# Layer-1 edge loop: double-buffered aggregation in PSUM and a deeper ring for the transposed one-hot matrices

A Trainium2 kernel in raw Bass, reviewed for correctness before it was run.

## The reference

~~~python
import numpy as np
import jax
import jax.numpy as jnp
def _softmax(x, axis=-1):
    return jax.nn.softmax(x, axis=axis)
def _gelu(x):
    return jax.nn.gelu(x, approximate=True)
def _silu(x):
    return jax.nn.silu(x)
def _sigmoid(x):
    return jax.nn.sigmoid(x)
def _layernorm(x, axis=-1, eps=1e-05):
    m = jnp.mean(x, axis=axis, keepdims=True)
    v = jnp.var(x, axis=axis, keepdims=True)
    return (x - m) / jnp.sqrt(v + eps)
def _scatter_add(tgt, idx, src, axis=0):
    return tgt.at[idx].add(src)
def _segment_sum(src, seg, n):
    return jax.ops.segment_sum(src, seg, n)
kernel_name = 'mk_gnn_preln_d2_gnn_r32_00f11a'
def setup_inputs(seed: int=0):
    np.random.seed(seed)
    _w = jnp.asarray
    def _rec_inputs():
        import jax
        import jax.numpy as jnp
        _gk = jax.random.key(seed)
        x = -8.776e-05 + 1 * jax.random.normal(jax.random.fold_in(_gk, 1), (3125, 256), jnp.float32)
        _s = jax.random.randint(jax.random.fold_in(_gk, 2), (25000,), 0, 3125, jnp.int32)
        _d = jax.random.randint(jax.random.fold_in(_gk, 3), (25000,), 0, 3125, jnp.int32)
        _loop = jnp.arange(3125, dtype=jnp.int32)
        src = jnp.concatenate([_s, _d, _loop])
        dst = jnp.concatenate([_d, _s, _loop])
        _o = jnp.argsort(dst, stable=True)
        src = src[_o]
        dst = dst[_o]
        edge_attr_64 = jax.random.uniform(jax.random.fold_in(_gk, 12), (53125, 64), jnp.float32, 0.0, 1)
        edge_weight = jax.random.uniform(jax.random.fold_in(_gk, 14), (53125,), jnp.float32, 0.0, 0.999995)
        return (x, src, dst, edge_attr_64, edge_weight)
    x, src, dst, edge_attr_64, edge_weight = _rec_inputs()
    def _L0_gnn_setup():
        import jax, jax.numpy as jnp
        import numpy as np
        N = 625
        E = 7500
        H = 256
        NH = 8
        HD = H // NH
        NRBF = 64
        EPS = 1e-05
        key = jax.random.key(seed)
        ks = jax.random.split(key, 20)
        s = 0.05
        return {'x': jax.random.normal(ks[0], (N, H), jnp.float32), 'edge_index': jax.random.randint(ks[1], (2, E), 0, N, dtype=jnp.int64), 'rbf': jax.random.uniform(ks[2], (E, NRBF), jnp.float32), 'cutoff': jax.random.uniform(ks[3], (E,), jnp.float32), 'w1': jax.random.normal(ks[4], (NRBF, H), jnp.float32) * s, 'b1': jnp.zeros((H,), jnp.float32), 'w2': jax.random.normal(ks[5], (H, H), jnp.float32) * s, 'b2': jnp.zeros((H,), jnp.float32), 'ln_w': jnp.ones((H,), jnp.float32), 'ln_b': jnp.zeros((H,), jnp.float32), 'wq': jax.random.normal(ks[6], (H, H), jnp.float32) * s, 'bq': jnp.zeros((H,), jnp.float32), 'wk': jax.random.normal(ks[7], (H, H), jnp.float32) * s, 'bk': jnp.zeros((H,), jnp.float32), 'wv': jax.random.normal(ks[8], (H, H), jnp.float32) * s, 'bv': jnp.zeros((H,), jnp.float32), 'wo': jax.random.normal(ks[9], (H, H), jnp.float32) * s, 'bo': jnp.zeros((H,), jnp.float32), 'gate': jnp.array([0.1], jnp.float32)}
    _L0_gnn_all = _L0_gnn_setup()
    _L0_gnn_in = {k: v for k, v in _L0_gnn_all.items() if k in ('w1', 'b1', 'w2', 'b2', 'ln_w', 'ln_b', 'wq', 'bq', 'wk', 'bk', 'wv', 'bv', 'wo', 'bo', 'gate')}
    del _L0_gnn_all
    def _L1_gnn_setup():
        import jax, jax.numpy as jnp
        import numpy as np
        N_NODES = 3125
        N_EDGES = 50000
        IN_FEATS = 256
        OUT_FEATS = 64
        NHEAD = 4
        ALPHA = 0.2
        key = jax.random.key(seed)
        k1, k2, k3, k4, k5, k6 = jax.random.split(key, 6)
        stdv_w = np.sqrt(6.0 / (IN_FEATS + OUT_FEATS * NHEAD))
        stdv_a = np.sqrt(6.0 / (NHEAD + OUT_FEATS))
        return {'x': jax.random.normal(k1, (N_NODES, IN_FEATS), dtype=jnp.float32), 'W': jax.random.uniform(k2, (IN_FEATS, OUT_FEATS * NHEAD), minval=-stdv_w, maxval=stdv_w, dtype=jnp.float32), 'a_l': jax.random.uniform(k3, (1, NHEAD, OUT_FEATS), minval=-stdv_a, maxval=stdv_a, dtype=jnp.float32), 'a_r': jax.random.uniform(k4, (1, NHEAD, OUT_FEATS), minval=-stdv_a, maxval=stdv_a, dtype=jnp.float32), 'row': jax.random.randint(k5, (N_EDGES,), 0, N_NODES, dtype=jnp.int32), 'col': jax.random.randint(k6, (N_EDGES,), 0, N_NODES, dtype=jnp.int32)}
    _L1_gnn_all = _L1_gnn_setup()
    _L1_gnn_in = {k: v for k, v in _L1_gnn_all.items() if k in ('W', 'a_l', 'a_r')}
    del _L1_gnn_all
    return {'x': x, 'src': src, 'dst': dst, 'edge_attr_64': edge_attr_64, 'edge_weight': edge_weight, 'L0_gnn_w1': _L0_gnn_in['w1'], 'L0_gnn_b1': _L0_gnn_in['b1'], 'L0_gnn_w2': _L0_gnn_in['w2'], 'L0_gnn_b2': _L0_gnn_in['b2'], 'L0_gnn_ln_w': _L0_gnn_in['ln_w'], 'L0_gnn_ln_b': _L0_gnn_in['ln_b'], 'L0_gnn_wq': _L0_gnn_in['wq'], 'L0_gnn_bq': _L0_gnn_in['bq'], 'L0_gnn_wk': _L0_gnn_in['wk'], 'L0_gnn_bk': _L0_gnn_in['bk'], 'L0_gnn_wv': _L0_gnn_in['wv'], 'L0_gnn_bv': _L0_gnn_in['bv'], 'L0_gnn_wo': _L0_gnn_in['wo'], 'L0_gnn_bo': _L0_gnn_in['bo'], 'L0_gnn_gate': _L0_gnn_in['gate'], 'L1_gnn_W': _L1_gnn_in['W'], 'L1_gnn_a_l': _L1_gnn_in['a_l'], 'L1_gnn_a_r': _L1_gnn_in['a_r']}
def reference(x, src, dst, edge_attr_64, edge_weight, L0_gnn_w1, L0_gnn_b1, L0_gnn_w2, L0_gnn_b2, L0_gnn_ln_w, L0_gnn_ln_b, L0_gnn_wq, L0_gnn_bq, L0_gnn_wk, L0_gnn_bk, L0_gnn_wv, L0_gnn_bv, L0_gnn_wo, L0_gnn_bo, L0_gnn_gate, L1_gnn_W, L1_gnn_a_l, L1_gnn_a_r):
    import jax
    import jax.numpy as jnp
    def _L0_gnn_ref(x, edge_index, rbf, cutoff, w1, b1, w2, b2, ln_w, ln_b, wq, bq, wk, bk, wv, bv, wo, bo, gate):
        import jax, jax.numpy as jnp
        import numpy as np
        N = 625
        E = 7500
        H = 256
        NH = 8
        HD = H // NH
        NRBF = 64
        EPS = 1e-05
        row, col = (edge_index[0], edge_index[1])
        n = x.shape[0]
        mu = jnp.mean(x, axis=-1, keepdims=True)
        var = jnp.mean((x - mu) ** 2, axis=-1, keepdims=True)
        xn = (x - mu) * jax.lax.rsqrt(var + EPS) * ln_w + ln_b
        w_phys = (jax.nn.silu(rbf @ w1 + b1) @ w2 + b2) * cutoff[:, None]
        msg_phys = xn[col] * w_phys
        Q = (xn @ wq + bq).reshape(n, NH, HD)
        K = (xn @ wk + bk).reshape(n, NH, HD)
        V = (xn @ wv + bv).reshape(n, NH, HD)
        q_e, k_e, v_e = (Q[row], K[col], V[col])
        scores = jnp.sum(q_e * k_e, axis=-1) / np.sqrt(HD)
        scores = scores * cutoff[:, None]
        attn = jax.nn.softmax(scores, axis=1)
        msg_attn = (attn[..., None] * v_e).reshape(-1, H)
        combined = msg_phys + gate * msg_attn
        aggr = jax.ops.segment_sum(combined, row, num_segments=n)
        return x + aggr @ wo + bo
    def _L1_gnn_ref(x, W, a_l, a_r, row, col):
        import jax, jax.numpy as jnp
        import numpy as np
        N_NODES = 3125
        N_EDGES = 50000
        IN_FEATS = 256
        OUT_FEATS = 64
        NHEAD = 4
        ALPHA = 0.2
        n = x.shape[0]
        h = (x @ W).reshape(n, NHEAD, OUT_FEATS)
        h = jnp.where(jnp.isnan(h), 0.0, h)
        h_l = (a_l * h).sum(-1)
        h_r = (a_r * h).sum(-1)
        e = h_l[row] + h_r[col]
        e = jnp.where(e > 0, e, ALPHA * e)
        m = jax.ops.segment_max(e, row, num_segments=n)
        m = jnp.where(jnp.isfinite(m), m, 0.0)
        ex = jnp.exp(e - m[row])
        denom = jax.ops.segment_sum(ex, row, num_segments=n)
        att = ex / (denom[row] + 1e-16)
        msg = att[:, :, None] * h[col]
        out = jax.ops.segment_sum(msg, row, num_segments=n)
        return out.reshape(n, NHEAD * OUT_FEATS)
    edge_index = jnp.stack([src, dst])
    h = jnp.maximum(_layernorm(x, axis=-1), 0.0)
    x = x + _L0_gnn_ref(h, edge_index, edge_attr_64, edge_weight, L0_gnn_w1, L0_gnn_b1, L0_gnn_w2, L0_gnn_b2, L0_gnn_ln_w, L0_gnn_ln_b, L0_gnn_wq, L0_gnn_bq, L0_gnn_wk, L0_gnn_bk, L0_gnn_wv, L0_gnn_bv, L0_gnn_wo, L0_gnn_bo, L0_gnn_gate)
    h = jnp.maximum(_layernorm(x, axis=-1), 0.0)
    x = x + _L1_gnn_ref(h, L1_gnn_W, L1_gnn_a_l, L1_gnn_a_r, src, dst)
    return x
_drawn_inputs = setup_inputs
def setup_inputs(seed=0):
    import zlib
    import numpy as np
    out = dict(_drawn_inputs(seed))
    spreads = {'L0_gnn_b1': (0.0, 0.1),
     'L0_gnn_b2': (0.0, 0.1),
     'L0_gnn_ln_w': (1.0, 0.2),
     'L0_gnn_ln_b': (0.0, 0.1),
     'L0_gnn_bq': (0.0, 2.0),
     'L0_gnn_bk': (0.0, 2.0),
     'L0_gnn_bv': (0.0, 0.741),
     'L0_gnn_bo': (0.0, 0.1)}
    factors = {'L0_gnn_wq': 6.764, 'L0_gnn_wk': 6.803}
    for name, (base, spread) in spreads.items():
        noise = np.random.default_rng([zlib.crc32(name.encode()), seed]).standard_normal(out[name].shape)
        drawn = base * np.exp(spread * noise) if base else spread * noise
        out[name] = jnp.asarray(drawn.astype(out[name].dtype))
    for name, factor in factors.items():
        out[name] = (out[name] * factor).astype(out[name].dtype)
    return out
~~~

## The kernel before

This version passed the check below.

Parts that the change does not touch are left out, as marked.

~~~python
from contextlib import ExitStack
import numpy as np
import concourse.bass as bass
from concourse import mybir
ALU = mybir.AluOpType
ACT = mybir.ActivationFunctionType
AX = mybir.AxisListType
DVE = mybir.EngineType.DVE
PE = mybir.EngineType.PE
ACT_ENGINE = mybir.EngineType.Activation
F32 = mybir.dt.float32
BF16 = mybir.dt.bfloat16
I32 = mybir.dt.int32
P = 128
EPS = 1e-5
BIG = 2.0 ** 100
NEW = 2.0 ** 110
FAR = 2.0 ** 120
SLOPE = 0.2
TINY = 1e-16
AHEAD = 2
class Step:
# ... lines 23 to 50 left out
def gnn_kernel(nc, x, src, dst, edge_attr_64, edge_weight, w1, b1, w2, b2, ln_w, ln_b, wq, bq, wk, bk,
               wv, bv, wo, bo, gate, W, a_l, a_r, out):
    N, H = x.shape
    E, RBF = edge_attr_64.shape
# ... lines 55 to 57 left out
    HE = HD1 + 1
    NT = -(-N // P)
    NLAST = N - (NT - 1) * P
    COLS = 16
    NBLK = -(-E // (P * COLS))
    CC = NBLK * COLS
    REST = E - (NBLK - 1) * P * COLS
    RP, RR = REST // COLS, REST % COLS
    QUADS = CC // 4
    GJ = 2
    GE = GJ * P
    NG = (E + NT * (GE - 1)) // GE
    NG = -(-NG // 4) * 4
    NS = NG * GE
    MINUSED = -(-E // GE)
    REC = H + 4
    KVX = 3 * H
    HR = NH1 * HE
    HP = HR + NH1
    ROW1 = HP + 3 * NH1 // 2
    SKIP = 65536.0
    BG = 4
    NB = NG // BG
    ME = BG + 1
    PARTS = 3 * NH1
    assert NS < SKIP and N < NT * P and QUADS % 8 == 0 and NT % 5 == 0 and NT % 4 == 1
    rec_dram = nc.dram_tensor("sorted_edges", [NS + NT * GE, REC], F32, kind="Internal").ap()
    kvx_dram = nc.dram_tensor("node_kvx", [N, KVX], F32, kind="Internal").ap()
    row1_dram = nc.dram_tensor("node_row1", [N, ROW1], F32, kind="Internal").ap()
    with ExitStack() as ctx:
        def sb(name, shape, dt=F32):
            return ctx.enter_context(nc.sbuf_tensor(name, shape, dt))
        def sem(name):
            return ctx.enter_context(nc.semaphore(name))
# ... lines 92 to 140 left out
        def carve(n):
            v = arena[:, at[0]:at[0] + n]
            at[0] += n
            assert at[0] <= arena_n, at[0]
            return v
        rbf = carve(2 * COLS * RBF).rearrange("p (s c n) -> p s c n", s=2, c=COLS)
# ... lines 147 to 149 left out
        carve(4 * 4 * REC)
        recA = work[:, NT * H:NT * H + 8 * 4 * REC].rearrange("p (s c n) -> p s c n", s=8, c=4)
        src_i = carve(CC).bitcast(I32)
        dst_i = carve(CC).bitcast(I32)
# ... lines 154 to 161 left out
        ended = carve(2 * NG).rearrange("p (s n) -> p s n", s=2)
        assert at[0] <= rows_at + 4 * 4 * REC
        at[0] = 0
        recB = carve(8 * GJ * REC).rearrange("p (s c n) -> p s c n", s=8, c=GJ)
        kvx_low = carve(4 * GJ * KVX).rearrange("p (s c n) -> p s c n", s=4, c=GJ)
        kvx_high = work[:, NT * H:NT * H + 4 * GJ * KVX].rearrange("p (s c n) -> p s c n", s=4, c=GJ)
        assert 4 * GJ * KVX <= NT * NH1 * HE
        prod = carve(GJ * H).rearrange("p (c n) -> p c n", c=GJ)
        msgP = carve(2 * GJ * H).rearrange("p (s c n) -> p s c n", s=2, c=GJ)
        msgA = carve(2 * GJ * H).rearrange("p (s c n) -> p s c n", s=2, c=GJ)
        at[0] = 0
        aT = carve(2 * H).rearrange("p (s c e) -> p s c e", s=2, c=2)
        h2 = carve(2 * H).rearrange("p (s n) -> p s n", s=2)
        isnan = carve(2 * H).bitcast(I32).rearrange("p (s n) -> p s n", s=2)
        zeros = carve(H)
        row1 = carve(4 * HR).rearrange("p (s n) -> p s n", s=4)
        hrp = carve(NT * (ROW1 - HR)).rearrange("p (t n) -> p t n", t=NT)
        hr_rest = carve(2 * NT * NH1).rearrange("p (s t n) -> p s t n", s=2, t=NT)
        hal = carve(2 * H).rearrange("p (s n) -> p s n", s=2)
        har = carve(2 * H).rearrange("p (s n) -> p s n", s=2)
        at[0] = 0
        row1_g = carve(16 * GJ * ROW1).rearrange("p (s c n) -> p s c n", s=16, c=GJ)
        msg1 = carve(2 * GJ * NH1 * HE).rearrange("p (s c n) -> p s c n", s=2, c=GJ)
        pen = carve(4 * GJ * P // 2).bitcast(BF16).rearrange("p (s n) -> p s n", s=4)
        hrT = carve(4 * GJ * P // 2).bitcast(BF16).rearrange("p (s n) -> p s n", s=4)
        gt_x, gt_y = (work[:, v:v + NB * ME].rearrange("p (b e) -> p b e", e=ME)
                      for v in (NT * (H + HR), NT * (H + HR) + NB * ME))
        apart = carve(NB * ME * ME).rearrange("p (b e f) -> p b e f", b=NB, e=ME)
        hq_flat = hq.rearrange("p t n -> p (t n)")
        oneh1 = hq_flat[:, 0:16 * GJ * P].rearrange("p (s c n) -> p s c n", s=16, c=GJ)
        onehT8 = hq_flat[:, 16 * GJ * P:24 * GJ * P].rearrange("p (s c n) -> p s c n", s=8, c=GJ)
        idxA = sb("idxA", [P, 8, 4], I32)
        idxB = sb("idxB", [P, 8, GJ], I32)
        srcB = sb("srcB", [P, 8, GJ])
        behind = NT * (H + NH1 * HE)
        oneh = work[:, behind:behind + 8 * GJ * P].rearrange("p (s c n) -> p s c n", s=8, c=GJ)
        behind += 8 * GJ * P
        onehT = work[:, behind:behind + 2 * GJ * P].rearrange("p (s c n) -> p s c n", s=2, c=GJ)
        away = sb("away", [P, 2, GJ, P])
        sc = sb("sc", [P, 2, GJ, NH0])
        smax = sb("smax", [P, 2, GJ])
        pe_ = sb("pe_", [P, 2, GJ, NH0])
        psum_ = sb("psum_", [P, 2, GJ])
        prec = sb("prec", [P, GJ])
        attn = sb("attn", [P, GJ, NH0])
        gmx = sb("gmx", [P, 2, NH1, ME])
        seen = sb("seen", [P, NH1, ME, ME])
        mfw = sb("mfw", [P, NH1, ME])
        zz = sb("zz", [P, BG + 1, NH1])
        hmx = sb("hmx", [P, 2, 2, BG + 1, NH1])
        mdiff = sb("mdiff", [P, 2, NH1])
        mscale = sb("mscale", [P, 2, NH1])
        ez = sb("ez", [P, BG * GJ, NH1])
        el = sb("el", [P, BG * GJ, NH1])
        es = sb("es", [P, BG * GJ, NH1])
        em = sb("em", [P, 2, BG * GJ, NH1])
        ew = sb("ew", [P, 2, BG * GJ, NH1])
        idxC = sb("idxC", [P, 4, BG, GJ], I32)
        srcC = sb("srcC", [P, 4, BG, GJ])
        selcol = sb("selcol", [P, NH1])
        sel = sb("sel", [P, NH1, P], BF16)
        ps = ctx.enter_context(nc.psum_tensor("ps", [P, 8, 512], F32))
        tr = (ps[:, 0, 0:2 * P], ps[:, 7, 0:2 * P])
        trh = (ps[0:PARTS, 0, 2 * P:4 * P], ps[0:PARTS, 7, 2 * P:4 * P])
        S = {}
        def s(name):
            if name not in S:
                S[name] = sem(name)
            return S[name]
        block = ctx.enter_context(nc.Block())
        def alone(eng):
            eng.sem_inc(s("waited_" + ("pool" if eng is nc.gpsimd else "dve")), 1)
        def tiles_of(eng, k, lag, count=8):
            _, values = nc.values_load_multi_w_load_instructions(
                gt_i[0:1, bass.ds(k * 8 + (16 - lag), count)], engines=(eng,), min_val=0, max_val=NT - 1,
                skip_runtime_bounds_check_because="the table's values are bounded by the minimum with NT - 1")
            return values
        def tiles16(eng, k, lag, half):
            _, values = nc.values_load_multi_w_load_instructions(
                gt_i[0:1, bass.ds(k * 16 + (16 - lag + 8 * half), 8)], engines=(eng,), min_val=0, max_val=NT - 1,
                skip_runtime_bounds_check_because="the table's values are bounded by the minimum with NT - 1")
            return values
        def rows_in(r):
            return s(f"kvx_in{r}") if r < 8 else s(f"scattered{r - 8}")
        def rows_base(r):
            return 32 * (NG // 8) if r < 8 else 16 * 4 * (QUADS // 8)
        def batch(st):
            return Step(st.k, st.u // BG, 16 // BG, NB)
        def heads_of(rows, st):
            return rows[:, st.slot(4), :].rearrange("p (h d) -> p h d", d=HE)[:, :, 0:HD1]
        def kvx_g(st):
            r = st.slot(8)
# ... lines 254 to 349 left out
        def _(pool):
# ... lines 351 to 364 left out
            def residual(st):
# ... lines 366 to 368 left out
                pool.tensor_tensor(xs[:, bass.ds(i, 1), :].rearrange("p a n -> p (a n)"),
                                   xs[:, bass.ds(i, 1), :].rearrange("p a n -> p (a n)"),
                                   hq[:, bass.ds(i, 1), :].rearrange("p a n -> p (a n)"), ALU.add).then_inc(
                                       s("xh"), 1)
            run(pool, NT, 5, 0, residual)
            pool.wait_ge(s("w_in"), 16 * 19)
            def affine(st):
# ... lines 376 to 381 left out
                alone(pool)
                pool.tensor_tensor(xn, xn, lnb_bc[:, :], ALU.add).then_inc(s("xn_ready"), 1)
            run(pool, NT, 4, 0, lambda st: affine(st) if st.real() else None)
            pool.wait_ge(s("pos_ready"), 1)
# ... lines 386 to 422 left out
            for r in range(4):
                pool.memset(row1[:, r, :].rearrange("p (h d) -> p h d", d=HE)[:, :, HD1:HE], 1.0).then_inc(
                    s("row1_fill"), 1)
            pool.memset(zeros, 0.0).then_inc(s("row1_fill"), 1)
# ... lines 427 to 438 left out
            def gather1(st):
                if not st.real():
                    return
                if st.u % BG == 0:
                    pool.wait_ge(s("idxC_ready"), batch(st).n + 1)
                if not st.first(16):
                    pool.wait_ge(s("msg1_ready"), st.n - 15)
                alone(pool)
                for j in range(GJ):
                    pool.indirect_dma_start(
                        row1_g[:, st.slot(16), j, :], None, row1_dram[:, :],
                        bass.IndirectOffsetOnAxis(ap=idxC[:, batch(st).slot(4), st.u % BG, j:j + 1], axis=0)).then_inc(
                            rows_in(st.slot(16)), 16)
            run(pool, NG, 16, 0, gather1)
        @block.scalar
        def _(act):
# ... lines 455 to 483 left out
            def mlp(st):
                if st.real():
                    if not st.first(8):
                        act.wait_ge(s(f"scattered{st.slot(8)}"), 64 * st.turn(8))
                    act.copy(idxA[:, st.slot(8), :], pos_i[:, bass.ds(st.n * 4, 4)]).then_inc(s("idxA_ready"), 1)
                c = st.back(2)
                st = st.back(1)
# ... lines 491 to 518 left out
            def layer0(f):
                if f.real():
                    r8 = f.slot(8)
                    act.wait_ge(s(f"rec_in{r8}"), 16 * f.turn(8) + 16)
                    if not f.first(8):
                        act.wait_ge(s(f"kvx_in{r8}"), 32 * f.turn(8))
                    act.copy(idxB[:, r8, :], recB[:, r8, :, H + 2]).then_inc(s("idxB_ready"), 1)
                    act.copy(srcB[:, r8, :], recB[:, r8, :, H + 1]).then_inc(s("srcB_ready"), 1)
                    act.copy(meta_s[:, bass.ds(f.n, 1), :, :].rearrange("p a c n -> p (a c) n"),
                             recB[:, r8, :, H + 1:H + 3]).then_inc(s("meta_s"), 1)
# ... lines 529 to 543 left out
                if c.real():
# ... lines 545 to 547 left out
                    r = c.slot(2)
                    act.copy(onehT[:, r, :, :], tr[r].rearrange("p (c e) -> p c e", c=GJ)).then_inc(s("onehT0"), 1)
                a = st.back(3)
                if a.real():
# ... lines 552 to 567 left out
            def node1(st):
# ... lines 569 to 575 left out
                if b.real():
                    act.wait_ge(s("h2_tr"), b.n + 1)
                    if not b.first(2):
                        act.wait_ge(s("w_mm"), b.n - 1)
                    act.copy(aT[:, b.slot(2), :, :], tr[b.slot(2)].rearrange(
                        "p (c e) -> p c e", c=2)).then_inc(s("h2T"), 1)
                c = st.back(2)
                if c.real():
                    act.wait_ge(s("w_mm"), c.n + 1)
                    if not c.first(4):
                        act.wait_ge(s(f"row1_out{c.slot(4)}"), 16 * c.turn(4))
                        act.wait_ge(s("hl_ready"), c.n - 3)
                    act.copy(heads_of(row1, c), ps[:, 1 + c.slot(2), 0:H].rearrange("p (h d) -> p h d", d=HD1)).then_inc(
                        s("h2c"), 1)
            run(act, NT, 4, 2, node1)
# ... lines 591 to 594 left out
            def indices(f):
                if not f.first(4):
                    act.wait_ge(s("hrT_mm"), BG * f.n - 3 * BG)
                m = meta_s[:, bass.ds(f.n * BG, BG), :, :]
                act.copy(idxC[:, f.slot(4), :, :], m[:, :, :, 1]).then_inc(s("idxC_ready"), 1)
                act.copy(srcC[:, f.slot(4), :, :], m[:, :, :, 0]).then_inc(s("srcC_ready"), 1)
            for i in range(2):
                indices(Step(0, i, 4, NB))
            def layer1(st):
                g, b = st.u % BG, batch(st)
                if g == 0:
                    f = b.back(-2)
                    if f.real():
                        indices(f)
                if st.real():
                    act.wait_ge(s("srcC_ready"), b.n + 1)
                    for j in range(GJ):
                        act.activation(away[:, st.slot(2), j, :], iota1[:, :], ACT.Abs,
                                       bias=srcC[:, b.slot(4), g, j:j + 1], scale=-1.0).then_inc(s("away1"), 1)
                    act.wait_ge(s("away1"), 2 * st.n + 2)
                    if not st.first(16):
                        act.wait_ge(s("agg1_ready"), st.n - 15)
                    act.activation(oneh1[:, st.slot(16), :, :], away[:, st.slot(2), :, :], ACT.Relu, bias=1.0,
                                   scale=-1.0).then_inc(s("oneh1"), 1)
                c = st.back(3)
                if c.real():
                    r = c.slot(2)
                    act.wait_ge(s("hrT_mm"), c.n + 1)
                    if not c.first(4):
                        act.wait_ge(s("hr_mm"), c.n - 3)
                    act.activation(pen[:, c.slot(4), :], tr[r], ACT.Copy, bias=-BIG, scale=BIG).then_inc(s("pen"), 1)
                    if not c.first(8):
                        act.wait_ge(s("hm_half"), 2 * batch(c).n - 2)
                    act.copy(onehT8[:, c.slot(8), :, :], tr[r].rearrange("p (c e) -> p c e", c=GJ)).then_inc(
                        s("onehT1"), 1)
                    act.copy(hrT[0:PARTS, c.slot(4), :], trh[r]).then_inc(s("hrT"), 1)
                if st.u % 8 == 0:
                    act_tiles[6] = tiles16(ACT_ENGINE, st.k, 6, st.u // 8)
                o = st.back(6)
                if o.real():
                    own, ob = hl[:, bass.ds(act_tiles[6][st.u % 8], 1), :], batch(o)
                    if o.u % BG == 0:
                        if not ob.first(2):
                            act.wait_ge(s("hm_half"), 2 * ob.n - 2)
                        act.copy(hmx[:, ob.slot(2), 0, 0:2, :], own.to_broadcast([P, 2, NH1])).then_inc(s("hl_set"), 1)
                    else:
                        act.copy(hmx[:, ob.slot(2), 0, 1 + o.u % BG, :], own.rearrange("p a n -> p (a n)")).then_inc(
                            s("hl_set"), 1)
                e = b.back(3)
                if g == 0 and e.real():
                    r = e.slot(2)
                    act.wait_ge(s("em"), e.n + 1)
                    if not e.first(2):
                        act.wait_ge(s("msg1_ready"), BG * e.n - BG)
                    act.activation(ew[:, r, :, :], em[:, r, :, :], ACT.Exp).then_inc(s("exp1"), 1)
                    act.wait_ge(s("mdiff"), e.n + 1)
                    if not e.first(2):
                        act.wait_ge(s("acc1_scaled"), e.n - 1)
# ... lines 653 to 655 left out
        def _(dve):
# ... lines 657 to 661 left out
            dve.wait_ge(s("iota"), 3)
            dve.tensor_scalar(ident[:, :], iota1[:, :], row_no[:, 0:1], None, ALU.is_equal).then_inc(s("ident"), 1)
            dve.tensor_scalar(ident_b[:, :], iota1[:, :], row_no[:, 0:1], None, ALU.is_equal).then_inc(s("ident"), 1)
            dve.tensor_scalar(upper[:, :], iota1[:, :], row_no[:, 0:1], None, ALU.is_gt).then_inc(s("ident"), 1)
            dve.wait_ge(s("ident"), 3)
            link(dve.reduce_sum(selcol[:, :], ident[:, 0:PARTS].rearrange("p (a h) -> p h a", h=NH1), axis=AX.X))
            dve.wait_ge(s("const"), 1)
            for h in range(NH1):
# ... lines 670 to 684 left out
            def rstds(n):
                dve.tensor_scalar(rstd[:, :], mv[:, :, 1], EPS, None, ALU.add).then_inc(s("var"), 1)
                dve.wait_ge(s("std"), n)
                link(dve.reciprocal(rstd[:, :], rstd[:, :]))
# ... lines 689 to 695 left out
            link(dve.tensor_single_scalar(part_i[:, :], src_i[:, :], P - 1, ALU.bitwise_and))
            dve.tensor_scalar(meta_in[:, :, 1], part_i[:, :], 1.0, None, ALU.add).then_inc(s("meta_in"), 1)
            dve.tensor_copy(meta_in[:, :, 2], dst_i[:, :]).then_inc(s("meta_in"), 1)
            dve.tensor_copy(meta_in[:, :, 0], cut_in[:, :]).then_inc(s("meta_in"), 1)
# ... lines 700 to 727 left out
            link(dve.tensor_tensor(zg_f[:, 0:NT], zg_f[:, 0:NT], keep, ALU.mult))
            dve.tensor_tensor(zg_i[:, :], zg_f[:, 0:NT], spare, ALU.add).then_inc(s("zg_ready"), 1)
            for b in range(2):
                dve.tensor_scalar(ended[:, b, :], iota_g[:, :], gend[:, b:b + 1], None, ALU.is_ge).then_inc(s("ended"), 1)
            for b in range(2, NT):
                dve.wait_ge(s("ended"), b - 1)
                dve.scalar_tensor_tensor(ended[:, b % 2, :], iota_g[:, :], gend[:, b:b + 1], ended[:, b % 2, :],
                                         ALU.is_ge, ALU.add).then_inc(s("ended"), 1)
            dve.wait_ge(s("ended"), NT)
            link(dve.tensor_tensor(gt_f[:, :], ended[:, 0, :], ended[:, 1, :], ALU.add))
# ... lines 738 to 742 left out
            def slots(c):
                part = rank[:, :, bass.ds(c * COLS, COLS)]
                yield dve.tensor_tensor(part, part, off[:, :].unsqueeze(2).to_broadcast([P, NT, COLS]),
                                        ALU.add).then_inc(s("slot_steps"), 1)
                dve.wait_ge(s("slot_steps"), 2 * c + 1)
                yield dve.tensor_tensor(part, part, oh[:, :, bass.ds(c * COLS, COLS)], ALU.mult).then_inc(
# ... lines 749 to 752 left out
            def node0(st):
# ... lines 754 to 757 left out
                dve.tensor_tensor(kvx_st[:, st.slot(4), 0:2 * H], ps[:, 1 + r, :], bqkv[:, 0:2 * H],
                                  ALU.add).then_inc(s("kv_ready"), 1)
                next(steps)
                dve.wait_ge(s("xh"), i + 1)
                dve.tensor_tensor(tile(hq, i), ps[:, 3 + r, 0:H], bqkv[:, 2 * H:3 * H], ALU.add).then_inc(
                    s("q_ready"), 1)
                next(steps)
# ... lines 765 to 768 left out
            dve.wait_ge(s("slots"), CC // COLS)
            dve.scalar_tensor_tensor(pos_i[:, :], pos_f[:, :], -1.0, tile_f[:, :], ALU.add, ALU.add).then_inc(
                s("pos_ready"), 1)
            def mlp(st):
# ... lines 773 to 780 left out
                if st.real():
# ... lines 782 to 786 left out
                    for t in range(2):
                        dve.wait_ge(s("row_mm"), 2 * st.n + t + 1)
                        dve.tensor_tensor(recA[:, r, 2 * t:2 * t + 2, 0:H],
                                          ps[:, 5 + t, :].rearrange("p (c n) -> p c n", c=2),
                                          b2_bc[:, :].unsqueeze(1).to_broadcast([P, 2, H]),
                                          ALU.add).then_inc(s("recA_ready"), 1)
            dve.wait_ge(s("meta_in"), 4)
            for r in range(4):
                dve.wait_ge(s(f"kvx_out{r}"), 16 * ((NT - r + 3) // 4))
            run(dve, QUADS, 8, 2, mlp)
            dve.tensor_tensor(xs[:, :, :], xs[:, :, :], bo_bc[:, :].unsqueeze(1).to_broadcast([P, NT, H]),
                              ALU.add).then_inc(s("xhb"), 1)
            dve.wait_ge(s("acc0_zero"), 1)
            def heads(v):
                return v.rearrange("p c (h d) -> p c h d", d=HD0)
            tiles = {}
            def layer0(st):
# ... lines 804 to 825 left out
                if c.real():
# ... lines 827 to 829 left out
                    dve.wait_ge(s("agg0_ready"), c.n + 1)
                    dve.tensor_tensor(acc, acc, ps[:, 3 + c.slot(2), 0:H], ALU.add).then_inc(s("acc0_done"), 1)
                if b.real():
                    dve.wait_ge(s("prec"), nb + 1)
# ... lines 834 to 847 left out
            def node1(st):
                if st.real():
                    i = st.n
                    dve.wait_ge(s("wo_mm"), i + 1)
                    dve.tensor_tensor(tile(xs, i), tile(xs, i), ps[:, 1 + st.slot(2), 0:H], ALU.add).then_inc(s("x1"), 1)
                st = st.back(1)
                if st.real():
# ... lines 855 to 908 left out
            def top(b, last):
                r = b.slot(2)
                dve.wait_ge(s("gmax"), last.n + 1)
                dve.tensor_tensor(seen[:, :, :, :], gmx[:, r, :, :].unsqueeze(2).to_broadcast([P, NH1, ME, ME]),
                                  apart[:, bass.ds(b.n, 1), :, :].to_broadcast([P, NH1, ME, ME]),
                                  ALU.add).then_inc(s("seen"), 1)
                dve.wait_ge(s("seen"), b.n + 1)
                dve.reduce_max(mfw[:, :, :], seen[:, :, :, :], axis=AX.X).then_inc(s("mfw"), 1)
                dve.wait_ge(s("mfw"), b.n + 1)
                dve.wait_ge(s("hl_set"), last.n + 1)
                dve.tensor_tensor(zz[:, :, :], mfw[:, :, :].rearrange("p h e -> p e h"), hmx[:, r, 0, :, :],
                                  ALU.add).then_inc(s("zz"), 1)
                dve.tensor_copy(gmx[:, 1 - r, :, 0], mfw[:, :, BG]).then_inc(s("carry"), 1)
                if not b.first(2):
                    dve.wait_ge(s("hm_half"), 2 * b.n - 2)
                dve.wait_ge(s("zz"), b.n + 1)
                dve.scalar_tensor_tensor(hmx[:, r, 1, :, :], zz[:, :, :], SLOPE, zz[:, :, :], ALU.mult,
                                         ALU.max).then_inc(s("hm_ready"), 1)
                if not b.first(2):
                    dve.wait_ge(s("mscale"), b.n - 1)
                dve.wait_ge(s("carry"), b.n + 1)
                dve.wait_ge(s("hm_ready"), b.n + 1)
                dve.tensor_tensor(mdiff[:, r, :], hmx[:, r, 1, 0, :], hmx[:, r, 1, 1, :], ALU.subtract).then_inc(
                    s("mdiff"), 1)
            def layer1(st):
                g, b = st.u % BG, batch(st)
                if st.u == 0:
                    tiles[8] = tiles16(DVE, st.k, 9, 0)
                c = st.back(9)
                if c.real():
                    acc = tile(acc1, tiles[8][st.u % 8])
                    if not c.first(1):
                        dve.wait_ge(s("acc1_done"), c.n)
                    if c.u % BG == 0:
                        k = batch(c)
                        dve.wait_ge(s("mscale"), k.n + 1)
                        dve.tensor_tensor(acc.rearrange("p (h d) -> p h d", d=HE),
                                          acc.rearrange("p (h d) -> p h d", d=HE),
                                          mscale[:, k.slot(2), :].unsqueeze(2).to_broadcast([P, NH1, HE]),
                                          ALU.mult).then_inc(s("acc1_scaled"), 1)
                        dve.wait_ge(s("acc1_scaled"), k.n + 1)
                    dve.wait_ge(s("agg1_ready"), c.n + 1)
                    dve.tensor_tensor(acc, acc, ps[:, 5, 0:NH1 * HE], ALU.add).then_inc(
                        s("acc1_done"), 1)
                if st.real():
                    bank = 1 + 2 * st.slot(2)
                    dve.wait_ge(s("hr_mm"), st.n + 1)
                    dve.reduce_max(gmx[:, b.slot(2), :, 1 + g],
                                   ps[:, bank:bank + 2, :].rearrange("p c (h e) -> p (c h) e", h=2),
                                   axis=AX.X).then_inc(s("gmax"), 1)
                if st.u == 7:
                    tiles[8] = tiles16(DVE, st.k, 9, 1)
                e = b.back(1)
                if g == 2 and e.real():
                    q, r = e.slot(4), e.slot(2)
                    hme = ps[:, 6, 0:BG * GJ * 2 * NH1].rearrange("p (c n) -> p c n", n=2 * NH1)
                    rows = row1_g[:, BG * q:BG * q + BG, :, :].rearrange("p s c n -> p (s c) n")
                    dve.wait_ge(s("hm_half"), 2 * e.n + 2)
                    dve.tensor_tensor(ez[:, :, :], hme[:, :, 0:NH1], rows[:, :, HR:HP], ALU.add).then_inc(s("ez"), 1)
                    dve.wait_ge(s("ez"), e.n + 1)
                    dve.scalar_tensor_tensor(el[:, :, :], ez[:, :, :], SLOPE, ez[:, :, :], ALU.mult,
                                             ALU.max).then_inc(s("es_steps"), 1)
                    dve.wait_ge(s("es_steps"), e.n + 1)
                    dve.tensor_tensor(es[:, :, :], el[:, :, :], hme[:, :, NH1:2 * NH1], ALU.subtract).then_inc(
                        s("es"), 1)
                    dve.wait_ge(s("es"), e.n + 1)
                    if not e.first(2):
# ... lines 976 to 978 left out
                if m.real():
                    gm = m.u % BG
                    if gm == 0:
                        dve.wait_ge(s("exp1"), batch(m).n + 1)
                    if not m.first(2):
                        dve.wait_ge(s("agg1_ready"), m.n - 1)
                    dve.tensor_tensor(msg1[:, m.slot(2), :, :].rearrange("p c (h d) -> p c h d", d=HE),
                                      row1_g[:, m.slot(16), :, 0:HR].rearrange("p c (h d) -> p c h d", d=HE),
                                      ew[:, batch(m).slot(2), GJ * gm:GJ * gm + GJ, :].unsqueeze(3).to_broadcast(
                                          [P, GJ, NH1, HE]), ALU.mult).then_inc(s("msg1_ready"), 1)
                if g == BG - 1 and st.real():
                    top(b, st)
            run(dve, NG, 16, 9, layer1)
            dve.wait_ge(s("acc1_done"), NG)
            accv = acc1.rearrange("p t (h d) -> p t h d", d=HE)
            link(dve.tensor_scalar(den[:, :, :], accv[:, :, :, HD1], TINY, None, ALU.add))
            link(dve.reciprocal(den[:, :, :], den[:, :, :]))
            def finish(st):
                i = st.n
                for h in range(NH1):
                    cols = slice(h * HD1, (h + 1) * HD1)
                    ins = dve.scalar_tensor_tensor(tile(xs, i)[:, cols], tile(acc1, i)[:, h * HE:h * HE + HD1],
                                                   tile(den, i)[:, h:h + 1], tile(xs, i)[:, cols], ALU.mult, ALU.add)
                ins.then_inc(s("out_ready"), 1)
            run(dve, NT, 5, 0, finish)
        @block.tensor
        def _(pe):
            def transposes(r, a, b, done):
                pe.transpose(tr[r][:, 0:P], a, ident[:, :])
                pe.transpose(tr[r][:, P:2 * P], b, ident[:, :]).then_inc(done, 1)
            pe.wait_ge(s("ident"), 3)
            pe.wait_ge(s("cnt_ready"), 1)
            pe.wait_ge(s("const"), 3)
            pe.matmul(ps[:, 5, 0:NT], ones[:, :], cnt[:, :], start=True, stop=True)
            pe.matmul(ps[:, 5, NT:2 * NT], upper[:, :], cnt[:, :], start=True, stop=True).then_inc(s("cnt_mm"), 1)
            pe.wait_ge(s("w_in"), 16 * 19)
            def node0(st):
# ... lines 1016 to 1088 left out
            def layer0(st):
# ... lines 1090 to 1108 left out
                if b.real():
# ... lines 1110 to 1114 left out
                    for j in range(GJ):
                        ins = pe.matmul(ps[:, 1 + r, j * H:(j + 1) * H], onehT[:, r, j, :],
                                        hq[:, bass.ds(t, 1), :].rearrange("p a n -> p (a n)"), start=True, stop=True)
                    ins.then_inc(s("qe_ready"), 1)
# ... lines 1119 to 1121 left out
            def proj(src_of, tr_ready, copied, tr_done, w, mm_done, bank_free):
                def body(st):
# ... lines 1124 to 1132 left out
                    if st.real():
# ... lines 1134 to 1136 left out
                            pe.wait_ge(bank_free, i - 1)
                        for c in range(2):
                            ins = pe.matmul(ps[:, 1 + r, 0:H], aT[:, r, c, :], w[:, c, :], start=c == 0,
                                            stop=c == 1)
                        ins.then_inc(mm_done, 1)
                return body
            def h2_of(st):
                return h2[:, st.slot(2), 0:P], h2[:, st.slot(2), P:2 * P]
            def transpose_acc(st):
                i = st.n
                return acc0[:, i, 0:P], acc0[:, i, P:2 * P]
            body = proj(transpose_acc, None, s("aT"), s("a_tr"), wo_sb, s("wo_mm"), s("x1"))
            for i in range(NT + 1):
                body(Step(i // 2, i % 2, 2, NT))
            pe.wait_ge(s("x1"), NT)
            run(pe, NT, 4, 1, proj(h2_of, s("h2"), s("h2T"), s("h2_tr"), W_sb, s("w_mm"), s("h2c")))
            pe.wait_ge(s("h2c"), NT)
            pe.wait_ge(s("sel"), NH1)
            def layer1(st):
                if st.real():
                    n, r, r16 = st.n, st.slot(2), st.slot(16)
                    pe.wait_ge(s("oneh1"), n + 1)
                    if not st.first(2):
                        pe.wait_ge(s("hrT"), n - 1)
                    transposes(r, oneh1[:, r16, 0, :], oneh1[:, r16, 1, :], s("oneh_tr1"))
                    pe.wait_ge(rows_in(r16), rows_base(r16) + 32 * st.turn(16) + 32)
                    for j in range(GJ):
                        ins = pe.matmul(trh[r][:, j * P:(j + 1) * P], row1_g[:, r16, j, HP:ROW1].bitcast(BF16),
                                        ident_b[:, :], start=True, stop=True)
                    ins.then_inc(s("hrT_mm"), 1)
                b = st.back(3)
                e = batch(b).back(1)
                if b.real():
                    n, r4, bank = b.n, b.slot(4), 1 + 2 * b.slot(2)
                    pe.wait_ge(s("pen"), n + 1)
                    pe.wait_ge(s("hrT"), n + 1)
                    if not b.first(2):
                        pe.wait_ge(s("gmax"), n - 1)
                    for half in range(2):
                        pe.matmul(ps[:, bank + half, :].rearrange("p (h e) -> p h e", h=2), ident_b[:, :],
                                  pen[:, r4, :].unsqueeze(1).to_broadcast([P, 2, GJ * P]), start=True, stop=False)
                        for h in range(2):
                            ins = pe.matmul(ps[:, bank + half, h * GJ * P:(h + 1) * GJ * P],
                                            sel[:, 2 * half + h, :], hrT[:, r4, :],
                                            start=False, stop=h == 1)
                    ins.then_inc(s("hr_mm"), 1)
                if b.u % BG in (1, 2) and e.real():
                    pe.wait_ge(s("onehT1"), BG * e.n + BG)
                    pe.wait_ge(s("hm_ready"), e.n + 1)
                    if not e.first(1):
                        pe.wait_ge(s("es"), e.n)
                    for g in range(BG // 2 * (b.u % BG - 1), BG // 2 * (b.u % BG)):
                        for j in range(GJ):
                            at_c = (g * GJ + j) * 2 * NH1
                            ins = pe.matmul(ps[:, 6, at_c:at_c + 2 * NH1],
                                            onehT8[:, (BG * e.u + g) % 8, j, :], hmx[:, e.slot(2), :, 1 + g, :],
                                            start=True, stop=True)
                    ins.then_inc(s("hm_half"), 1)
                d = st.back(12)
                if d.real():
                    n, r, r16 = d.n, d.slot(2), d.slot(16)
                    pe.wait_ge(s("msg1_ready"), n + 1)
                    if not d.first(1):
                        pe.wait_ge(s("acc1_done"), n)
                    for j in range(GJ):
                        ins = pe.matmul(ps[:, 5, 0:NH1 * HE], oneh1[:, r16, j, :], msg1[:, r, j, :],
                                        start=j == 0, stop=j == GJ - 1)
                    ins.then_inc(s("agg1_ready"), 1)
            run(pe, NG, 16, 12, layer1)
def run8(eng, total, body):
    for u in range(8):
        body(0, u)
    with eng.Fori(1, total // 8 - 1) as k:
        for u in range(8):
            body(k, u)
    for t in range(total // 8 * 8 - 8, total + 2):
        body(t // 8, t % 8)
_INS = ["x", "src", "dst", "edge_attr_64", "edge_weight", "L0_gnn_w1", "L0_gnn_b1", "L0_gnn_w2", "L0_gnn_b2",
        "L0_gnn_ln_w", "L0_gnn_ln_b", "L0_gnn_wq", "L0_gnn_bq", "L0_gnn_wk", "L0_gnn_bk", "L0_gnn_wv",
        "L0_gnn_bv", "L0_gnn_wo", "L0_gnn_bo", "L0_gnn_gate", "L1_gnn_W", "L1_gnn_a_l", "L1_gnn_a_r"]
def kernel(**inputs):
    import concourse.bacc as _bacc
    from concourse.bass_utils import run_bass_kernel_spmd as _run
    nc = _bacc.Bacc("TRN2", target_bir_lowering=False, num_devices=1)
    arrays, args = {}, []
    for name in _INS:
        a = np.ascontiguousarray(inputs[name])
        arrays[f"in_{name}"] = a
        args.append(nc.dram_tensor(f"in_{name}", a.shape, mybir.dt.from_np(a.dtype), kind="ExternalInput").ap())
    shape = inputs["x"].shape
    o = nc.dram_tensor("out_0", shape, F32, kind="ExternalOutput").ap()
# ... lines 1228 to 1231 left out
~~~

## The change

The change loosens the coupling between engines in the layer-1 edge loop. The aggregation result gets two PSUM homes, the old one in bank 5 and a second in the unused upper columns of bank 6, so TensorE can start group n while VectorE is still adding group n-1. The transposed one-hots move from eight slots in `hq` to sixteen slots in the part of `work` that layer 0 no longer needs, so ScalarE waits on `hm_half` two batches later. An unused semaphore on the transposes is dropped.

~~~diff
--- before.py
+++ after.py
@@ -188,9 +188,10 @@
                       for v in (NT * (H + HR), NT * (H + HR) + NB * ME))
         apart = carve(NB * ME * ME).rearrange("p (b e f) -> p b e f", b=NB, e=ME)
         hq_flat = hq.rearrange("p t n -> p (t n)")
         oneh1 = hq_flat[:, 0:16 * GJ * P].rearrange("p (s c n) -> p s c n", s=16, c=GJ)
-        onehT8 = hq_flat[:, 16 * GJ * P:24 * GJ * P].rearrange("p (s c n) -> p s c n", s=8, c=GJ)
+        onehT16 = work[:, 0:16 * GJ * P].rearrange("p (s c n) -> p s c n", s=16, c=GJ)
+        assert 16 * GJ * P <= NT * H
         idxA = sb("idxA", [P, 8, 4], I32)
         idxB = sb("idxB", [P, 8, GJ], I32)
         srcB = sb("srcB", [P, 8, GJ])
         behind = NT * (H + NH1 * HE)
@@ -220,8 +221,10 @@
         srcC = sb("srcC", [P, 4, BG, GJ])
         selcol = sb("selcol", [P, NH1])
         sel = sb("sel", [P, NH1, P], BF16)
         ps = ctx.enter_context(nc.psum_tensor("ps", [P, 8, 512], F32))
+        agg1 = (ps[:, 5, 0:NH1 * HE], ps[:, 6, 248:248 + NH1 * HE])
+        assert BG * GJ * 2 * NH1 <= 248 and 248 + NH1 * HE <= 512
         tr = (ps[:, 0, 0:2 * P], ps[:, 7, 0:2 * P])
         trh = (ps[0:PARTS, 0, 2 * P:4 * P], ps[0:PARTS, 7, 2 * P:4 * P])
         S = {}
         def s(name):
@@ -622,11 +625,11 @@
                     act.wait_ge(s("hrT_mm"), c.n + 1)
                     if not c.first(4):
                         act.wait_ge(s("hr_mm"), c.n - 3)
                     act.activation(pen[:, c.slot(4), :], tr[r], ACT.Copy, bias=-BIG, scale=BIG).then_inc(s("pen"), 1)
-                    if not c.first(8):
-                        act.wait_ge(s("hm_half"), 2 * batch(c).n - 2)
-                    act.copy(onehT8[:, c.slot(8), :, :], tr[r].rearrange("p (c e) -> p c e", c=GJ)).then_inc(
+                    if not c.first(16):
+                        act.wait_ge(s("hm_half"), 2 * batch(c).n - 6)
+                    act.copy(onehT16[:, c.slot(16), :, :], tr[r].rearrange("p (c e) -> p c e", c=GJ)).then_inc(
                         s("onehT1"), 1)
                     act.copy(hrT[0:PARTS, c.slot(4), :], trh[r]).then_inc(s("hrT"), 1)
                 if st.u % 8 == 0:
                     act_tiles[6] = tiles16(ACT_ENGINE, st.k, 6, st.u // 8)
@@ -947,9 +950,9 @@
                                           mscale[:, k.slot(2), :].unsqueeze(2).to_broadcast([P, NH1, HE]),
                                           ALU.mult).then_inc(s("acc1_scaled"), 1)
                         dve.wait_ge(s("acc1_scaled"), k.n + 1)
                     dve.wait_ge(s("agg1_ready"), c.n + 1)
-                    dve.tensor_tensor(acc, acc, ps[:, 5, 0:NH1 * HE], ALU.add).then_inc(
+                    dve.tensor_tensor(acc, acc, agg1[c.slot(2)], ALU.add).then_inc(
                         s("acc1_done"), 1)
                 if st.real():
                     bank = 1 + 2 * st.slot(2)
                     dve.wait_ge(s("hr_mm"), st.n + 1)
@@ -1157,9 +1160,10 @@
                     n, r, r16 = st.n, st.slot(2), st.slot(16)
                     pe.wait_ge(s("oneh1"), n + 1)
                     if not st.first(2):
                         pe.wait_ge(s("hrT"), n - 1)
-                    transposes(r, oneh1[:, r16, 0, :], oneh1[:, r16, 1, :], s("oneh_tr1"))
+                    for j in range(GJ):
+                        pe.transpose(tr[r][:, j * P:(j + 1) * P], oneh1[:, r16, j, :], ident[:, :])
                     pe.wait_ge(rows_in(r16), rows_base(r16) + 32 * st.turn(16) + 32)
                     for j in range(GJ):
                         ins = pe.matmul(trh[r][:, j * P:(j + 1) * P], row1_g[:, r16, j, HP:ROW1].bitcast(BF16),
                                         ident_b[:, :], start=True, stop=True)
@@ -1188,19 +1192,19 @@
                     for g in range(BG // 2 * (b.u % BG - 1), BG // 2 * (b.u % BG)):
                         for j in range(GJ):
                             at_c = (g * GJ + j) * 2 * NH1
                             ins = pe.matmul(ps[:, 6, at_c:at_c + 2 * NH1],
-                                            onehT8[:, (BG * e.u + g) % 8, j, :], hmx[:, e.slot(2), :, 1 + g, :],
+                                            onehT16[:, (BG * e.u + g) % 16, j, :], hmx[:, e.slot(2), :, 1 + g, :],
                                             start=True, stop=True)
                     ins.then_inc(s("hm_half"), 1)
                 d = st.back(12)
                 if d.real():
                     n, r, r16 = d.n, d.slot(2), d.slot(16)
                     pe.wait_ge(s("msg1_ready"), n + 1)
-                    if not d.first(1):
-                        pe.wait_ge(s("acc1_done"), n)
+                    if not d.first(2):
+                        pe.wait_ge(s("acc1_done"), n - 1)
                     for j in range(GJ):
-                        ins = pe.matmul(ps[:, 5, 0:NH1 * HE], oneh1[:, r16, j, :], msg1[:, r, j, :],
+                        ins = pe.matmul(agg1[r], oneh1[:, r16, j, :], msg1[:, r, j, :],
                                         start=j == 0, stop=j == GJ - 1)
                     ins.then_inc(s("agg1_ready"), 1)
             run(pe, NG, 16, 12, layer1)
 def run8(eng, total, body):
~~~

## The check

The check is the build for the chip, then a run in the instruction-level simulator with its race detector on. The run must end, and the outputs must be finite and agree with the reference within bounds. The ways it can end:

A. it passes
B. a data race: two accesses to the same memory (SBUF, PSUM or DRAM) that nothing orders, a PSUM bank conflict among them
C. a semaphore race: a wait that different increments can meet, or an increment or clear that is not ordered with a wait and can change what the wait sees
D. deadlock or hang: instructions wait on each other for ever, whether the build finds the cycle, the simulator stops, or the run times out
E. NaN or inf turns up in an output or on the way
F. wrong values: finite, but they differ from the reference by more than the check allows
G. a read of memory that was never written or still holds another tile's data, or an access out of bounds
H. the build refuses the kernel: no space, an operand or instruction that the hardware rules do not allow, or a check of the builder such as low-precision accumulation
I. the chip stops the program with an error

## The review, before the run

**Bank 6, the riskiest place.** Before, in the layer-1 loop bank 6 held only the `hme` block, columns 0:64 (BG·GJ·2·NH1 = 64). Now `agg1[1]` sits at `ps[:, 6, 248:508]`. The assert proves that the columns are disjoint, but the bank is shared. The Trainium skill's PSUM page says that two engines touching one bank and quadrant at once collide even on disjoint columns. So bank 6 needs ordering in both directions.

*TensorE writes `agg1[1]` while VectorE reads `hme`.*
- VectorE reads `hme` of batch e in `ez` and `es` at its step 4e+6.
- The odd aggregation 4e-3 finishes first, because `acc` in that step waits `agg1_ready`.
- The next odd one, 4e-1, waits `msg1_ready` ≥ 4e. If `m` lags by 7 or 8 steps (that line is not shown), this message is made after the wait on `es`. This direction is probably ordered.

*TensorE writes `hme` while VectorE reads `agg1[1]`.*
- The first half for batch e is written at TensorE step 4e+8 (b = 4e+5, `b.u % BG == 1`).
- One step earlier, d = 4e-5, which is odd, filled `agg1[1]`. VectorE reads it with `dve.tensor_tensor(acc, acc, agg1[c.slot(2)], ALU.add)` at its step 4e+4, where c = 4e-5.
- Before the first half TensorE waits `onehT1` ≥ 4e+4, `hm_ready` ≥ e+1 and `es` ≥ e. In the same step, where `b` is real, it also waits `gmax` ≥ 4e+4.
- `hm_ready` e+1 comes from `top` at the end of VectorE step 4e+3. `gmax` 4e+4 also comes from step 4e+3, and `es` e from step 4e+2. All precede the read.
- The last `acc1_done` wait on TensorE was for d = 4e-5, at `n - 1` = 4e-6. That covers the add of 4e-7 only.
- The ScalarE chain (`oneh1`, `pen`, `hrT`) depends on `em`, `mdiff`, `agg1_ready` and `acc1_scaled` values that are also older than this add.

With e = 2: TensorE step 16 writes `ps[:, 6, 0:32]` after `hm_ready` ≥ 3. VectorE, having signalled it in step 11, issues `mdiff` as its only compute instruction before it reads `ps[:, 6, 248:508]` for group 3 in step 12. Nothing orders the two. They are also close in time, since one `hm_ready` increment releases TensorE just before the add. The pattern repeats for every batch from 2 on. The second half is safe while `b` is real: its step then waits `gmax` ≥ 4e+5, which follows the add. A wait on `acc1_done` ≥ 4e-4 before the first half would close the gap.

**Accumulation bits.** `start=True` on `hme` clears the bits of all of bank 6. The two matmuls of an aggregation are adjacent on TensorE, so no `hme` matmul falls between them. Safe.

**Reuse of the aggregation buffers.** Group n overwrites group n-2, and `acc1_done` ≥ n-1 covers exactly that. The parity of `d.slot(2)` and `c.slot(2)` agrees. Safe.

**`onehT16` indexing and reuse.** The writer uses slot c mod 16; the reader uses `(BG * e.u + g) % 16` with e.u in -2..1, which gives the same slots. Overwriting c-16 needs batch(c)-4 consumed, so `hm_half` ≥ 2(batch-4)+2 = 2·batch-6, as written. Safe.

**`onehT16` placement.** It needs 16·256 = 4096 columns, and NT·H = 25·256 = 6400. This appears to be `acc0`, last read by the TensorE transposes in `transpose_acc`. The first ScalarE write waits `hrT_mm`, which TensorE issues later in order. Safe unless a hidden alias also lives there.

**The dropped `oneh_tr1`.** ScalarE waits `hrT_mm`, issued after both transposes; no visible line waits `oneh_tr1`. The hidden gaps in layer 1 are short. Safe.

**Deadlock.** The edited waits only became weaker, and no awaited increment was seen to vanish.

**Other looser waits.** `hmx`, `pen`, `hrT`, `ew` and `mscale` keep their own reuse waits and did not rely on the old `hm_half` wait.

**Numerics and build.** The arithmetic is unchanged, each matmul output stays in one bank (508 ≤ 512), and dtypes are as before.

Least trust: the first-half `hme` matmuls against the add from `agg1[1]`.

A 0.24, B 0.67, C 0.01, D 0.02, E 0.01, F 0.02, G 0.01, H 0.01, I 0.01

Forecast: B

## The result

The version failed with a data race.

~~~text
PsumBankConflict: PSUM bank conflict (core 0): DVE READ(ps) and the earlier PE WRITE(ps) both use PSUM bank 6, partitions 0-31, and nothing orders them: the earlier instruction is PE instruction #3844 and engine DVE is only synchronized with PE instructions through #3830. Two engines may not access one 2048-byte PSUM bank within the same 32-partition quadrant at the same time, reads included and whether or not their bytes overlap (here partitions 0-127 on PE and 0-127 on DVE): the bank is one single-ported RAM per partition and the hardware does not arbitrate. On trn2 the NEFF runs to completion and NRT reports TRAINIUM_NC_ERROR_TYPE_PSUM_COLLISION (NRT_EXEC_COMPLETED_WITH_ERR, code 1004), a colliding read can return corrupted data and a colliding Activation or DVE write is mostly dropped; measured for every pairing of a PE write, an Activation read or write and a DVE read or write in one block, clean across quadrants and across banks. Order the two with a semaphore wait, or put them on different banks. (neuron-cc's scheduler fences such pairs, in a pass concourse does not run; Tile serializes the accesses to each PSUM bank.)
Prior Instruction I-10972 :  PE Matmult out=[dt.float32@ps_set+3096:[[4096, 128], [1, 8]]] in=[dt.float32@hmx_set+8:[[80, 128], [20, 2], [1, 4]], dt.float32@work_set+2432:[[15600, 128], [1, 128]]] start_tensor_calc=True stop_tensor_calc=True tile_size=(128, 128) tile_position=(0, 0)  update:S[hm_half]++1
Current Instruction I-7261 : DVE TensorTensor out=[dt.float32@work_set:R[DVE_tmp_7268][[15600, 128], [1, 260]]] in=[dt.float32@work_set:R[DVE_tmp_7268][[15600, 128], [1, 260]], dt.float32@ps_set+3320:[[4096, 128], [1, 260]]] op=AluOpType.add  update:S[acc1_done]++1
~~~

## The repair

A later version passed the same check. Against the failing version:

~~~diff
--- before.py
+++ after.py
@@ -216,20 +216,18 @@
         el = sb("el", [P, BG * GJ, NH1])
         es = sb("es", [P, BG * GJ, NH1])
         em = sb("em", [P, 2, BG * GJ, NH1])
         ew = sb("ew", [P, 2, BG * GJ, NH1])
         idxC = sb("idxC", [P, 4, BG, GJ], I32)
         srcC = sb("srcC", [P, 4, BG, GJ])
         selcol = sb("selcol", [P, NH1])
         sel = sb("sel", [P, NH1, P], BF16)
         ps = ctx.enter_context(nc.psum_tensor("ps", [P, 8, 512], F32))
-        agg1 = (ps[:, 5, 0:NH1 * HE], ps[:, 6, 248:248 + NH1 * HE])
-        assert BG * GJ * 2 * NH1 <= 248 and 248 + NH1 * HE <= 512
         tr = (ps[:, 0, 0:2 * P], ps[:, 7, 0:2 * P])
         trh = (ps[0:PARTS, 0, 2 * P:4 * P], ps[0:PARTS, 7, 2 * P:4 * P])
         S = {}
         def s(name):
             if name not in S:
                 S[name] = sem(name)
             return S[name]
         block = ctx.enter_context(nc.Block())
         def alone(eng):
@@ -945,19 +943,19 @@
                     if c.u % BG == 0:
                         k = batch(c)
                         dve.wait_ge(s("mscale"), k.n + 1)
                         dve.tensor_tensor(acc.rearrange("p (h d) -> p h d", d=HE),
                                           acc.rearrange("p (h d) -> p h d", d=HE),
                                           mscale[:, k.slot(2), :].unsqueeze(2).to_broadcast([P, NH1, HE]),
                                           ALU.mult).then_inc(s("acc1_scaled"), 1)
                         dve.wait_ge(s("acc1_scaled"), k.n + 1)
                     dve.wait_ge(s("agg1_ready"), c.n + 1)
-                    dve.tensor_tensor(acc, acc, agg1[c.slot(2)], ALU.add).then_inc(
+                    dve.tensor_tensor(acc, acc, ps[:, 5, 0:NH1 * HE], ALU.add).then_inc(
                         s("acc1_done"), 1)
                 if st.real():
                     bank = 1 + 2 * st.slot(2)
                     dve.wait_ge(s("hr_mm"), st.n + 1)
                     dve.reduce_max(gmx[:, b.slot(2), :, 1 + g],
                                    ps[:, bank:bank + 2, :].rearrange("p c (h e) -> p (c h) e", h=2),
                                    axis=AX.X).then_inc(s("gmax"), 1)
                 if st.u == 7:
                     tiles[8] = tiles16(DVE, st.k, 9, 1)
@@ -1194,22 +1192,22 @@
                             at_c = (g * GJ + j) * 2 * NH1
                             ins = pe.matmul(ps[:, 6, at_c:at_c + 2 * NH1],
                                             onehT16[:, (BG * e.u + g) % 16, j, :], hmx[:, e.slot(2), :, 1 + g, :],
                                             start=True, stop=True)
                     ins.then_inc(s("hm_half"), 1)
                 d = st.back(12)
                 if d.real():
                     n, r, r16 = d.n, d.slot(2), d.slot(16)
                     pe.wait_ge(s("msg1_ready"), n + 1)
-                    if not d.first(2):
-                        pe.wait_ge(s("acc1_done"), n - 1)
+                    if not d.first(1):
+                        pe.wait_ge(s("acc1_done"), n)
                     for j in range(GJ):
-                        ins = pe.matmul(agg1[r], oneh1[:, r16, j, :], msg1[:, r, j, :],
+                        ins = pe.matmul(ps[:, 5, 0:NH1 * HE], oneh1[:, r16, j, :], msg1[:, r, j, :],
                                         start=j == 0, stop=j == GJ - 1)
                     ins.then_inc(s("agg1_ready"), 1)
             run(pe, NG, 16, 12, layer1)
 def run8(eng, total, body):
     for u in range(8):
         body(0, u)
     with eng.Fori(1, total // 8 - 1) as k:
         for u in range(8):
             body(k, u)
~~~

## Which parts matter

Each of these was run through the same check:

- only the part of the repair at lines 954 to 954 (from `dve.tensor_tensor(acc, acc, agg1[c.slot(2)], ALU.add).then_inc(`) of the failing version: failed with a data race, as before
- only the part of the repair at lines 1203 to 1206 (from `if not d.first(2):`) of the failing version: failed with a data race, as before
- the repair without its part at lines 225 to 226 (from `agg1 = (ps[:, 5, 0:NH1 * HE], ps[:, 6, 248:248 + NH1 * HE])`) of the failing version: passed the check

## Why

**The fault.** The change puts the second aggregation result in bank 6: `agg1 = (ps[:, 5, 0:NH1 * HE], ps[:, 6, 248:248 + NH1 * HE])`. TensorE already writes the `hme` block of each batch to columns 0:64 of that bank. The assert proves that the columns are apart, but the rule is per bank and quadrant. So every VectorE read of `agg1[1]` must also be ordered against the `hme` matmuls, and for the first half of each batch from e = 2 on it is not.

**Decoding the message.** The PE output `ps_set+3096` is 6·512 + 24, that is bank 6, column 24. `at_c` is 24 for g = 1, j = 1, the last matmul of the first half, which carries `hm_half`. Its operand `work_set+2432` is 9·256 + 128, slot 9 of `onehT16`, so `e.u` is -2 (e mod 4 is 2). The DVE operand `ps_set+3320` is bank 6, column 248, so it is the add of an odd group.

**Order of events for batch e.**
- TensorE step 4e+7 runs the aggregation of group 4e-5 into `agg1[1]` and raises `agg1_ready`.
- TensorE step 4e+8 writes the first half of `hme`.
- VectorE step 4e+4 waits for that `agg1_ready`, then reads `agg1[1]` in its add.

The add knows TensorE only up to the last aggregation matmul. After it, TensorE issues 2 transposes, 2 matmuls into `trh`, 6 into the `hr` banks and 4 into `hme`, 14 in all. The tool's #3830 and #3844 differ by 14, which fits if waits are not counted.

In the other direction, TensorE's last `acc1_done` wait before the first half is `n - 1` = 4e-6. That covers the add of group 4e-7, not of 4e-5. `hm_ready`, `gmax` and `es` at the counts awaited there all come from VectorE steps up to 4e+3, before the add.

The first batch where this can happen is e = 2: group 3, TensorE step 16, VectorE step 12. The operands fit e = 2, but every e with `e.u` = -2 has the same ones, so the operands alone do not prove the trip.

**The repair.** Two parts of the diff together remove the race. The add reads `ps[:, 5, 0:NH1 * HE]` again, and the aggregation writes there again with `acc1_done` ≥ n.
- Only the read changed: still a data race. By the code, even group n then overwrites bank 5 with a wait covering only group n-2, while the add of n-1 may be reading it.
- Only the write and its wait changed: still a data race. Odd adds still read bank 6, and the wait at step 4e+7 asks only for 4e-5, one short of the add of group 4e-5.
- Everything except the removal of the `agg1` definition and its assert: passed. Those two lines are dead code by then.

Which bank or group the first two runs reported is not shown.

This is a cure, not a silencing. In the layer-1 loop bank 6 holds only `hme` again, ordered by `hm_half` and `es`, and each aggregation waits for the previous add. The price is the double buffering.

`onehT16`, its `hm_half` wait and the dropped `oneh_tr1` remain in the passing version and have nothing to do with the failure.

**Not settled.** Keeping both buffers and adding a wait on `acc1_done` ≥ 4e-4 before the first half would order this pair (not run). Whether other pairs in bank 6 would then still conflict is not shown.

## On a chip

Yes, if the two overlap in time. The Trainium skill's page "PSUM — Partial Sum Buffer" reports that a TensorE write meeting a VectorE read in one bank and quadrant raises a collision error even on disjoint columns, and that colliding readers mostly get wrong data, which here would go into `acc1`. No chip run of this kernel is shown.

## The review in hindsight

The forecast was right and named the pair that the tool reported: the first-half `hme` matmuls against the add from `agg1[1]`. The deciding step was to treat bank 6 as one resource despite the disjoint columns, then count TensorE's last `acc1_done` wait: "That covers the add of 4e-7 only." Checking that `hm_ready`, `gmax` and `es` also predate the add closed the routes through those semaphores.

One claim went further than the code shows. "They are also close in time" was argued from a single `hm_ready` increment, although TensorE in that step also waits for the gathered rows through `rows_in(r16)`, so when it is released was not worked out. Its waits for `pen`, `hrT` and `onehT1` do not weaken the claim: `top` waits for an `hl_set` that ScalarE raises after them. The verdict did not need it, since missing order alone is enough for this check.

The opposite direction, `agg1[1]` written while `hme` is read, was left at "probably ordered"; it depends on a lag that is not printed, and no run settles it.

## What to carry to other kernels

When a buffer moves into spare columns of a PSUM bank, list every other user of that bank and find an order for each pair across engines, in both directions; an assert on columns proves nothing about that order. When a wait is relaxed from the previous group to the one before it, recount it against each matmul that follows on that engine, not only against reuse of the same buffer. The reader, the writer and its wait have to move together: here each half of the repair alone still raced.
